# A change to a kernel

A Trainium2 kernel in Tile for eight cores. Each change is traced through the code before it is run; then its result is given, and at the end why.

## The inputs

From the reference program:

~~~python
kernel_name = 'mk_cond_resid_d1_seqx_r4_586c96'
~~~

The reference program's inputs, by name, type and shape, before any split over the cores:

~~~text
x: bfloat16 [128, 64, 1024]
cond_512: bfloat16 [128, 128]
L0_cond_weights: bfloat16 [4, 64, 64, 3]
L0_cond_biases: bfloat16 [4, 64]
L0_cond_mod_w: bfloat16 [4, 64, 128]
L0_cond_mod_b: bfloat16 [4, 64]
~~~

## The kernel

This version passes the check below.

~~~python
from concourse import mybir
import concourse.bass as bass
from concourse.libnrt import ArmIdentity
from concourse.kernels.custom_comms.operand import get_peer_info
from concourse.masks import make_identity
ET = mybir.EngineType
AF = mybir.ActivationFunctionType
OP = mybir.AluOpType
BF = mybir.dt.bfloat16
F32 = mybir.dt.float32
CHIP = [list(range(8))]
NPAIR = 8
NB = 2 * NPAIR
def input_shard_spec():
    return {"x": (("core_a", "core_b", "hbm"), None, None), "cond_512": (("core_a", "core_b", "hbm"), None)}
def kernel(tc, ins, outs):
    nc = tc.nc
    x, cond = ins["x"], ins["cond_512"]
    wts, bia, mw, mb = ins["L0_cond_weights"], ins["L0_cond_biases"], ins["L0_cond_mod_w"], ins["L0_cond_mod_b"]
    out = outs[0]
    mm = nc.tensor.matmul
    V, A, P = nc.vector, nc.scalar, nc.gpsimd
    xv = x[:, :, :].rearrange("(j s) c l -> (s c) j l", s=2)
    ov = out[:, :, :].rearrange("(k j s) c l -> s j c k l", k=8, s=2)
    pa = {ArmIdentity(k, n=128).logical: ArmIdentity(k, n=128).pa for k in range(128)}
    LO, HI = slice(0, 64), slice(64, 128)
    HALF = (LO, HI)
    with tc.sbuf_pool(name="cst", bufs=1) as cst, tc.sbuf_pool(name="wk", bufs=4) as wk, \
            tc.psum_pool(name="ps", bufs=1) as ps, \
            tc.manual_schedule(engines={ET.PE, ET.Activation, ET.DVE}):
        BUFS = {"l1": 2, "h": 1, "lt": 1, "z": 2, "m": 2}
        def psum(tag):
            return ps.tile([128, 512], F32, name="ps_" + tag, tag=tag, bufs=BUFS[tag])
        def sb(shape, name, dt=BF):
            return cst.tile(shape, dt, name=name)
        WN = sb([128, 2, 192], "WN")
        CN = sb([16, 128], "CN")
        MW = sb([128, 2, 128], "MW")
        MBI = sb([4, 2, 64], "MBI")
        X = sb([128, NPAIR, 1024], "X")
        wsrc = wts[:, :, :, :].rearrange("(m a) o i k -> (a o) m (i k)", a=2)
        nc.sync.dma_start(out=MW[:], in_=mw[:, :, :].rearrange("(a l) i s -> (l i) a s", l=2))
        nc.sync.dma_start(out=CN[:], in_=cond[:, :])
        nc.sync.dma_start(out=WN[:], in_=wsrc)
        nc.sync.dma_start(out=MBI[:, 0, :], in_=mb[:, :])
        nc.sync.dma_start(out=MBI[:, 1, :], in_=bia[:, :])
        nc.sync.dma_start(out=X[:, 0, :], in_=xv[:, 0, :])
        nc.sync.dma_start(out=X[:, 1, :], in_=xv[:, 1, :])
        nc.sync.dma_start(out=X[:, 2:5, :], in_=xv[:, 2:5, :])
        nc.sync.dma_start(out=X[:, 5:8, :], in_=xv[:, 5:8, :])
        WNv = WN[:, :, :].rearrange("p l (i k) -> p l k i", k=3)
        def wt(l, k):
            return WNv[HALF[l % 2], l // 2, k, :]
        WZ = sb([128, 512], "WZ")
        EPS = sb([128, 1], "EPS", F32)
        DUM = sb([128, 1], "DUM", F32)
        V.memset(EPS[:], 576e-8)
        V.memset(WZ[:], 0.0)
        A.activation(DUM[:], EPS[:], AF.Sqrt)
        pwarm = psum("z")
        def filler(dst, n, cols=512):
            for _ in range(n):
                mm(dst[:, 0:cols], WZ[:, 0:128], WZ[:, 0:cols], start=True, stop=True)
        filler(pwarm, 4)
        filler(pwarm, 1, 96)
        I1 = sb([128, 128], "I1")
        make_identity(nc, I1[:])
        I2 = sb([128, 64], "I2")
        ISS = sb([128, 3, 64], "ISS")
        P1B = sb([128, 5, 64], "P1B")
        P2 = sb([128, 3, 64], "P2")
        P3O = sb([128, 4, 64], "P3O")
        G4 = sb([128, 4, 64], "G4")
        P3F = sb([128, 6, 64], "P3F")
        K2N = sb([64, 6, 64], "K2N")
        HSB = [sb([128, 6, 64], f"HS{q}") for q in range(3)]
        XBS = sb([128, NPAIR, 2, 10], "XBS")
        Y1B = sb([64, NPAIR, 2, 2, 8], "Y1B")
        Y2B = sb([128, NPAIR, 2, 2, 8], "Y2B")
        Y3B = sb([128, NPAIR, 2, 2, 10], "Y3B")
        for t in (P1B, G4, *HSB):
            V.memset(t[:], 0.0)
        for t in (XBS, Y1B, Y2B, Y3B, P3F):
            P.memset(t[:], 0.0)
        V.tensor_tensor(I2[:], I1[:, 0:64], I1[:, 64:128], OP.add)
        for q, v in enumerate((.25, .75, .25)):
            V.tensor_scalar(ISS[:, q, :], I2[:], v, None, OP.mult)
        def fir(dst, l, order, k, h):
            w = HALF[l % 2]
            q, c = (((0, 0), (1, 1), (1, 0)), ((0, 1), (0, 0), (1, 1)))[order[h]][k]
            mm(dst[HALF[h], q * 64:q * 64 + 128], wt(l, k), ISS[w, c:c + 2, :].rearrange("p q o -> p (q o)"),
               start=(k == 0), stop=(k == 2), skip_group_check=True)
        S = sb([128, 4, 16], "S", F32)
        S2 = sb([128, 4, 16], "S2")
        E1 = sb([128, 16], "E1", F32)
        E2 = sb([128, 16], "E2", F32)
        E3 = sb([128, 16], "E3", F32)
        B1 = sb([128, 16], "B1", F32)
        B2 = sb([128, 16], "B2")
        Q2 = sb([128, 16], "Q2")
        BN = sb([128, 4, 16], "BN")
        S1P = sb([128, NPAIR], "S1P", F32)
        D4P = sb([128, NPAIR], "D4P", F32)
        NR = sb([128, 4, 16], "NR", F32)
        D = sb([128, 4, 16], "D", F32)
        MT = sb([128, 272], "MT")
        SQ = sb([128, 2, 192], "SQ")
        WS = sb([128, 2, 64], "WS")
        BC = sb([128, 8], "BC", F32)
        SQv = SQ[:, :, :].rearrange("p l (i k) -> p l k i", k=3)
        pt = psum("z")
        mm(pt[:, 0:128], MW[:, 0, :], I1[:], start=True, stop=True)
        mm(pt[:, 128:256], MW[:, 1, :], I1[:], start=True, stop=True)
        mm(pt[:, 256:272], CN[:], I1[0:16, 0:16], start=True, stop=True)
        A.activation(MT[:], pt[:, 0:272], AF.Copy)
        V.tensor_tensor(SQ[:], WN[:], WN[:], OP.mult)
        fill = psum("l1")
        filler(fill, 1)
        filler(fill, 1, 192)
        psS, psT = psum("m"), psum("l1")
        for l in (2, 0, 1, 3):
            for h in range(2):
                mm((psT if l == 2 else psS)[HALF[h], l * 16:l * 16 + 16], MT[:, l * 64:l * 64 + 64], MT[:, 256:272], start=True, stop=True)
        for h in range(2):
            mm(psS[HALF[h], 32:48], MT[:, 128:192], MT[:, 256:272], start=True, stop=True)
        pbi = psum("h")
        for q in range(2):
            for h in range(2):
                mm(pbi[HALF[h], 4 * q:4 * q + 4], MBI[:, q, :], I1[0:4, 0:4], start=True, stop=True)
        V.tensor_copy(BC[:], pbi[:, 0:8])
        filler(fill, 1, 512)
        A.activation(S2[:, 2, :], psT[:, 32:48], AF.Square, bias=BC[:, 2:3])
        V.tensor_tensor(S[:], psS[:, 0:64].rearrange("p (l b) -> p l b", l=4), BC[:, 0:4].unsqueeze(2).broadcast_to([128, 4, 16]), OP.add)
        for s in range(2):
            P.tensor_copy(S1P[HALF[s], :], S[HALF[s], 0, s::2])
        P.tensor_tensor(E2[:], S[:, 1, :], S[:, 2, :], OP.mult)
        P.tensor_scalar(B2[:], S[:, 2, :], BC[:, 5:6], 2.0, OP.mult, OP.mult)
        P.tensor_scalar(Q2[:], S[:, 2, :], BC[:, 5:6], 0.25, OP.mult, OP.mult)
        B2M = sb([128, 16, 2, 6], "B2M")
        P.tensor_copy(B2M[:], B2[:].unsqueeze(2).unsqueeze(3).broadcast_to([128, 16, 2, 6]))
        P.tensor_tensor(B2M[LO, :, 0, 0], B2[LO, :], Q2[LO, :], OP.subtract)
        P.tensor_tensor(B2M[HI, :, 1, 5], B2[HI, :], Q2[HI, :], OP.subtract)
        V.tensor_tensor(S2[:, 0:2, :], S[:, 0:2, :], S[:, 0:2, :], OP.mult)
        V.tensor_tensor(S2[:, 3, :], S[:, 3, :], S[:, 3, :], OP.mult)
        pq, pg = psum("m"), psum("lt")
        pw = psum("z")
        for l in range(2):
            for k in range(3):
                for h in range(2):
                    mm(pw[HALF[h], l * 64:l * 64 + 64], SQv[HALF[h], l, k, :], I2[HALF[h], :], start=(k == 0), stop=(k == 2))
        A.activation(WS[:, :, :].rearrange("p l o -> p (l o)"), pw[:, 0:128], AF.Copy)
        p0, p3o = psum("l1"), psum("h")
        kp = ((0, 1), (None, 0), (2, None), (1, 2))
        def raw0(k, h):
            mm(p0[HALF[h], k * 64:k * 64 + 64], wt(0, k), I2[LO, :], start=True, stop=True)
        def raw2(q, h):
            k = kp[q][h]
            mm(p3o[HALF[h], q * 64:q * 64 + 64], wt(2, k or 0), (WZ[LO, 0:64] if k is None else I2[LO, :]), start=True, stop=True)
        for k in range(3):
            for h in range(2):
                fir(pq, 1, (0, 1), k, h)
                raw2(k, 1 - h)
        for h in range(2):
            raw2(3, h)
        for k in range(3):
            for h in range(2):
                raw0(k, h)
        A.activation(P3O[:, :, :].rearrange("p k o -> p (k o)"), p3o[:, 0:256], AF.Copy)
        def demod(ls, tag):
            psD = psum(tag)
            for l in ls:
                for h in range(2):
                    mm(psD[HALF[h], l * 16:l * 16 + 16], WS[HALF[l % 2], l // 2, :], S2[HALF[l % 2], l, :], start=True, stop=True)
            sel = slice(ls[0], ls[-1] + 1, 2)
            A.activation(NR[:, sel, :], psD[:, 0:64].rearrange("p (l b) -> p l b", l=4)[:, sel, :], AF.Sqrt, bias=EPS[:])
        A20 = wk.tile([128, 3, 64], BF, name="A2")
        V.tensor_scalar(A20[:, :, :].rearrange("p k o -> p (k o)"), pq[:, 0:192], S[:, 1, 0:1], S[:, 2, 0:1], OP.mult, OP.mult)
        demod((2,), "z")
        demod((1, 3), "m")
        demod((0,), "z")
        for k in range(3):
            for h in range(2):
                fir(pg, 3, (1, 0), k, h)
        pf = psum("z")
        for n, (t, q) in enumerate(((0, 0), (3, 0), (1, 1), (2, 1))):
            mm(pf[HI, t * 64:t * 64 + 192], ISS[HI, q, :], WNv[HI, 0, :, :], start=(n == 0), stop=(n == 3), skip_group_check=True)
            if n < 3:
                mm(pf[LO, n * 64:n * 64 + 64], wt(2, n), I2[LO, :], start=True, stop=True)
        A.activation(P2[:, :, :].rearrange("p k o -> p (k o)"), pq[:, 0:192], AF.Copy)
        A.activation(G4[LO, 1:4, :].rearrange("p k o -> p (k o)"), pg[LO, 0:192], AF.Copy, scale=.5)
        A.activation(G4[HI, 0:3, :].rearrange("p k o -> p (k o)"), pg[HI, 0:192], AF.Copy, scale=.5)
        A.activation(K2N[:, :, :].rearrange("p k o -> p (k o)"), pf[HI, 0:384], AF.Copy)
        A.activation(P3F[LO, 2:5, :].rearrange("p k o -> p (k o)"), pf[LO, 0:192], AF.Copy)
        A.activation(P3F[HI, 1:4, :].rearrange("p k o -> p (k o)"), pf[LO, 0:192], AF.Copy)
        def stage_w1(j):
            P1S = wk.tile([128, 5, 64], BF, name="P1S")
            V.tensor_scalar(P1S[:, :, :].rearrange("p k o -> p (k o)"), P1B[:, :, :].rearrange("p k o -> p (k o)"), S1P[:, j:j + 1], None, OP.mult)
            return P1S
        def stage_l1(j, P1S, pl=None, segs=((0, 511),)):
            pl = pl or [psum("l1"), psum("l1")]
            for lo, n in segs:
                for d in range(4):
                    for s in range(2):
                        mm(pl[s][:, lo:lo + n], P1S[HALF[s], d:d + 2, :].rearrange("p k o -> p (k o)"), X[HALF[s], j, d + 2 * lo:d + 2 * lo + 2 * n - 1:2],
                           start=(d == 0), stop=(d == 3), skip_group_check=True)
            return pl
        def stage_a2(b, eng=V):
            A2 = wk.tile([128, 3, 64], BF, name="A2")
            eng.tensor_scalar(A2[:, :, :].rearrange("p k o -> p (k o)"), P2[:, :, :].rearrange("p k o -> p (k o)"), E2[:, b:b + 1], None, OP.mult)
            return A2
        def stage_h(b, A2):
            ph = psum("h")
            a = A2[:, :, :].rearrange("p k o -> p (k o)")
            mm(ph[:, 0:192], P3O[:, 2:4, :].rearrange("p k o -> p (k o)"), a, start=True, stop=False, skip_group_check=True)
            mm(ph[:, 64:256], P3O[:, 0:2, :].rearrange("p k o -> p (k o)"), a, start=False, stop=True, skip_group_check=True)
            return ph
        def stage_hs(b, ph):
            A.activation(HSB[b % 3][:, 1:5, :].rearrange("p k o -> p (k o)"), ph[:, 0:256], AF.Copy, scale=E3[:, b:b + 1])
        def stage_c(b):
            pc = psum("lt")
            g = G4[:, :, :].rearrange("p k o -> p (k o)")
            for q in range(5):
                mm(pc[:, q * 64:q * 64 + 256], HSB[b % 3][:, 4 - q:6 - q, :].rearrange("p k o -> p (k o)"), g, start=(q == 0), stop=(q == 4), skip_group_check=True)
            return pc
        def stage_lt(b, pc, split=False):
            LT = wk.tile([128, 8, 64], BF, name="LT")
            lt = LT[:, :, :].rearrange("p k o -> p (k o)")
            if split:
                for q in range(2):
                    A.activation(lt[:, q * 256:q * 256 + 256], pc[:, q * 256:q * 256 + 256], AF.Copy)
            else:
                A.activation(lt, pc[:], AF.Copy)
            return LT
        def stage_y(b, pl):
            Y1 = wk.tile([128, 512], BF, name="Y1")
            A.activation(Y1[:, 0:511], pl[b % 2][:, 0:511], AF.Identity, scale=E1[:, b:b + 1], bias=B1[:, b:b + 1])
            return Y1
        def stage_xz(j):
            XZ = wk.tile([128, 1024], BF, name="XZ")
            V.tensor_scalar(XZ[:, 4:1020], X[:, j, 4:1020], BZ[:, j:j + 1], None, OP.add)
            return XZ
        def stage_z(b, LT, Y1, XZ):
            j, s = divmod(b, 2)
            r = HALF[s]
            pz = psum("z")
            for e in range(4):
                mm(pz[:, 0:508], LT[:, 2 * e:2 * e + 2, :].rearrange("p k o -> p (k o)"), Y1[:, e:e + 508], start=(e == 0), stop=(e == 3))
            for par, rr in ((1, LO), (0, HI)):
                c = slice(4 + par, 1019 + par, 2)
                V.scalar_tensor_tensor(O[r, j, c], pz[rr, 0:508], D4P[r, j:j + 1], XZ[r, c], OP.mult, OP.add)
        O = sb([128, NPAIR, 1024], "O")
        OE = sb([64, 520], "OE")
        BZ = sb([128, NPAIR], "BZ", F32)
        def boundary(j0, j1, eng=V):
            n = j1 - j0
            b0, b1 = 2 * j0, 2 * j1
            jj = slice(j0, j1)
            sp = S1P[:, jj].unsqueeze(2).broadcast_to([128, n, 8])
            eng.tensor_tensor(XBS[:, jj, 0, 2:10], X[:, jj, 0:8], sp, OP.mult)
            eng.tensor_tensor(XBS[:, jj, 1, 0:8], X[:, jj, 1016:1024], sp, OP.mult)
            yield
            for s in range(2):
                p1 = psum("m" if s == 0 or j0 else "h")
                r = HALF[s]
                w = n * 16
                pv = p1[0:64, 0:w].rearrange("p (j a k) -> p j a k", j=n, a=2)
                for k in range(3):
                    for a in range(2):
                        mm(pv[:, :, a, :], P1B[r, k + 1, :], XBS[r, jj, a, k:k + 8], start=(k == 0 and a == 0), stop=False, skip_group_check=True)
                mm(p1[0:64, 0:w], I1[r, s * 64:s * 64 + 64], BN[r, 0, b0 + s:b1:2].unsqueeze(2).broadcast_to([64, n, 16]),
                   start=False, stop=True, skip_group_check=True)
                for a, q in ((0, 1), (1, 0)):
                    V.tensor_tensor(Y1B[:, jj, s, a, q:q + 7], pv[:, :, a, q:q + 7], E1[0:64, b0 + s:b1:2].unsqueeze(2).broadcast_to([64, n, 7]), OP.mult)
            yield
            p2 = psum("m")
            w = n * 24
            y1 = Y1B[:, jj, :, :, :].rearrange("p j s a k -> p (j s a) k")
            for d, t in ((0, 4), (1, 2), (2, 0)):
                mm(p2[:, 0:w], K2N[:, t:t + 2, :].rearrange("p k o -> p (k o)"), y1[:, :, d:d + 6], start=(d == 0), stop=(d == 2))
            bb = slice(b0, b1)
            Y2T = wk.tile([128, 2 * n, 12], BF, name=f"Y2T{j0}")
            V.tensor_tensor(Y2T[:], p2[:, 0:w].rearrange("p (b c) -> p b c", b=2 * n), E2[:, bb].unsqueeze(2).broadcast_to([128, 2 * n, 12]), OP.mult)
            y2 = Y2B[:, jj, :, :, :].rearrange("p j s a k -> p (j s) a k")
            V.tensor_tensor(y2[:, :, :, 1:7], Y2T[:, :, :].rearrange("p b (a k) -> p b a k", a=2), B2M[:, bb], OP.add)
            yield
            p3 = psum("m")
            y2m = Y2B[:, jj, :, :, :].rearrange("p j s a k -> p (j s a) k")
            for d in range(3):
                mm(p3[:, 0:w], P3F[:, 2 * d:2 * d + 2, :].rearrange("p k o -> p (k o)"), y2m[:, :, d:d + 6], start=(d == 0), stop=False)
            mm(p3[:, 0:w], I1[:], BN[:, 2, bb].unsqueeze(2).broadcast_to([128, 2 * n, 12]), start=False, stop=True)
            p3v = p3[:, 0:w].rearrange("p (b a k) -> p b a k", b=2 * n, a=2)
            y3 = Y3B[:, jj, :, :, :].rearrange("p j s a k -> p (j s) a k")
            for h in range(2):
                r = HALF[h]
                V.tensor_tensor(y3[r, :, :, 2 - h:8 - h], p3v[r], E3[r, bb].unsqueeze(2).unsqueeze(3).broadcast_to([64, 2 * n, 2, 6]), OP.mult)
            yield
            p4 = psum("m")
            p4v = p4[:, 0:n * 8].rearrange("p (j a k) -> p j a k", j=n, a=2)
            for s in range(2):
                r = HALF[s]
                for a, q in ((0, 0), (1, 2)):
                    for m in range(4):
                        mm(p4v[r, :, a, :], G4[:, m, :], Y3B[:, jj, s, a, q + m:q + m + 4], start=(m == 0 and a == 0), stop=False, skip_group_check=True)
                mm(p4[r, 0:n * 8], I1[:, 0:64], BN[:, 3, b0 + s:b1:2].unsqueeze(2).broadcast_to([128, n, 8]), start=False, stop=True, skip_group_check=True)
            ZB = wk.tile([128, n, 8], F32, name=f"ZB{j0}")
            V.tensor_tensor(ZB[:], p4[:, 0:n * 8].rearrange("p (j k) -> p j k", j=n), D4P[:, jj].unsqueeze(2).broadcast_to([128, n, 8]), OP.mult)
            if j0 == 0:
                V.tensor_tensor(OE[:, 0:4], ZB[LO, 0, 0:4], X[LO, 0, 0:4], OP.add)
                V.tensor_tensor(OE[:, 516:520], ZB[LO, 0, 4:8], X[LO, 0, 1020:1024], OP.add)
            V.tensor_tensor(O[:, jj, 0:4], ZB[:, :, 0:4], X[:, jj, 0:4], OP.add)
            V.tensor_tensor(O[:, jj, 1020:1024], ZB[:, :, 4:8], X[:, jj, 1020:1024], OP.add)
        a2s, w1s, xz, ys, lts, pls = {}, {}, {}, {}, {}, {}
        early, late = boundary(0, 2, P), boundary(2, NPAIR)
        next(early)
        V.tensor_copy(P1B[:, 1:4, :].rearrange("p k o -> p (k o)"), p0[:, 0:192])
        D0 = sb([128, 1], "D0", F32)
        V.reciprocal(D0[:], NR[:, 2, 0:1])
        w1s[0] = stage_w1(0)
        ph = stage_h(0, A20)
        P.tensor_scalar(BN[:, 2, :], NR[:, 2, :], BC[:, 6:7], None, OP.mult)
        P.tensor_scalar(BN[:, 3, :], NR[:, 3, :], BC[:, 7:8], None, OP.mult)
        pls[0] = stage_l1(0, w1s[0], segs=((127, 259),))
        V.tensor_scalar(HSB[0][:, 1:5, :].rearrange("p k o -> p (k o)"), ph[:, 0:256], S[:, 3, 0:1], D0[:], OP.mult, OP.mult)
        V.reciprocal(D[:, 2:4, :].rearrange("p l b -> p (l b)"), NR[:, 2:4, :].rearrange("p l b -> p (l b)"))
        V.tensor_tensor(E3[:], D[:, 2, :], S[:, 3, :], OP.mult)
        for s in range(2):
            P.tensor_copy(D4P[HALF[s], :], D[HALF[s], 3, s::2])
        V.reciprocal(D[:, 0:2, :].rearrange("p l b -> p (l b)"), NR[:, 0:2, :].rearrange("p l b -> p (l b)"))
        V.tensor_tensor(E1[:], D[:, 0, :], D[:, 1, :], OP.mult)
        V.tensor_scalar(B1[:], D[:, 1, :], BC[:, 4:5], None, OP.mult)
        P.tensor_scalar(BN[:, 0, :], NR[:, 0, :], BC[:, 4:5], None, OP.mult)
        a2s[1] = stage_a2(1, P)
        ys[0] = wk.tile([128, 512], BF, name="Y1")
        A.activation(ys[0][:, 127:386], pls[0][0][:, 127:386], AF.Identity, scale=E1[:, 0:1], bias=B1[:, 0:1])
        pb = psum("m")
        for d in range(2):
            mm(pb[:, 0:16], P3O[:, 2 * d:2 * d + 2, :].rearrange("p k o -> p (k o)"), B2[:], start=(d == 0), stop=False)
        mm(pb[:, 0:16], I1[:], BN[:, 2, :], start=False, stop=True)
        Y3I = sb([128, 16], "Y3I")
        V.tensor_tensor(Y3I[:], pb[:, 0:16], E3[:], OP.mult)
        pc = stage_c(0)
        lts[0] = stage_lt(0, pc, split=True)
        pb2 = psum("m")
        for s in range(2):
            for m in range(4):
                mm(pb2[HALF[s], 0:8], G4[:, m, :], Y3I[:, s::2], start=(m == 0), stop=False)
            mm(pb2[HALF[s], 0:8], I1[:, 0:64], BN[:, 3, s::2], start=False, stop=True)
        V.tensor_tensor(BZ[:], pb2[:, 0:8], D4P[:], OP.mult)
        XZ0 = sb([128, 1600], "XZ0")
        V.tensor_scalar(XZ0[:, 4:1020], X[:, 0, 4:1020], BZ[:, 0:1], None, OP.add)
        xz[0] = XZ0
        def zmm(dst, lo, n):
            for e in range(4):
                mm(dst, lts[0][:, 2 * e:2 * e + 2, :].rearrange("p k o -> p (k o)"), ys[0][:, e + lo:e + lo + n], start=(e == 0), stop=(e == 3))
        def ends(t):
            return t[:, 0:512].rearrange("p (a q) -> p a q", a=4)[:, ::3, 0:127]
        next(early)
        pz = psum("z")
        zmm(pz[:, 0:252], 128, 252)
        for par, rr in ((1, LO), (0, HI)):
            c = slice(260 + par, 763 + par, 2)
            V.scalar_tensor_tensor(O[LO, 0, c], pz[rr, 0:252], D4P[LO, 0:1], XZ0[LO, c], OP.mult, OP.add)
        stage_l1(0, w1s[0], pls[0], segs=((0, 127), (386, 125)))
        A.activation(ends(ys[0]), ends(pls[0][0]), AF.Identity, scale=E1[:, 0:1], bias=B1[:, 0:1])
        stage_hs(1, stage_h(1, a2s[1]))
        a2s[2] = stage_a2(2)
        next(early)
        pz = psum("z")
        zmm(pz[:, 0:128], 0, 128)
        zmm(pz[:, 128:256], 380, 128)
        for par, rr in ((1, LO), (0, HI)):
            V.scalar_tensor_tensor(OE[:, 4 + par:516 + par].rearrange("p (a q) -> p a q", a=2)[:, :, 0:256:2],
                                   pz[rr, 0:256].rearrange("p (a q) -> p a q", a=2), D4P[LO, 0:1],
                                   XZ0[LO, 4 + par:1524 + par].rearrange("p (a q) -> p a q", a=2)[:, :, 0:256:2], OP.mult, OP.add)
        next(early)
        ys[1] = stage_y(1, pls[0])
        lts[1] = stage_lt(1, stage_c(1))
        next(early, None)
        stage_hs(2, stage_h(2, a2s[2]))
        w1s[1] = stage_w1(1)
        a2s[3] = stage_a2(3)
        stage_z(1, lts[1], ys[1], xz[0])
        pls[1] = stage_l1(1, w1s[1])
        ys[2] = stage_y(2, pls[1])
        for b in range(1, NB):
            j = b // 2
            next(late, None)
            if b + 1 < NB:
                lts[b + 1] = stage_lt(b + 1, stage_c(b + 1))
            if b + 2 < NB:
                stage_hs(b + 2, stage_h(b + 2, a2s[b + 2]))
            if b + 3 < NB:
                a2s[b + 3] = stage_a2(b + 3)
            if b % 2 == 0 and j + 1 < NPAIR:
                pls[j + 1] = stage_l1(j + 1, w1s[j + 1])
            if b % 2 == 1 and j + 1 < NPAIR:
                xz[j + 1] = stage_xz(j + 1)
                if j + 2 < NPAIR:
                    w1s[j + 2] = stage_w1(j + 2)
            if b + 2 < NB:
                ys[b + 2] = stage_y(b + 2, pls[(b + 2) // 2])
            next(late, None)
            if b > 1:
                stage_z(b, lts[b], ys[b], xz[j])
        R = sb([128, NPAIR, 7, 1024], "R")
        RE = sb([64, 7, 520], "RE")
        chunks = [(LO, 0)] + [(HALF[s], j) for j in range(NPAIR - 1) for s in range(2)] + [(slice(0, 128), NPAIR - 1)]
        MID, EA, EB = slice(260, 764), slice(0, 260), slice(764, 1024)
        with tc.collective(replica_groups=CHIP, shared_outs=[R[:], RE[:]], sems=len(chunks)) as cc:
            for arm in tc.SwitchCoreId([ET.Pool, ET.SP], n=128):
                rank = arm.logical % 8
                base = arm.logical - rank
                if rank != 0:
                    p = get_peer_info(arm.pa, pa[base])
                    def send(dst, src, n):
                        cc.remote_dma(dst, src, remote_sem=cc.sems[n], pid=p.peer_pid, routing_id=p.peer_routing_id, dma_engine_mask=p.peer_dma_mask)
                    for n, (r, j) in enumerate(chunks):
                        if n == 0:
                            send(R[LO, 0, rank - 1, MID], O[LO, 0, MID], 0)
                        elif n == 1:
                            send(RE[:, rank - 1, :], OE[:], 1)
                        else:
                            send(R[r, j, rank - 1, :], O[r, j, :], n)
                else:
                    cc.wait_entry_barrier(synchronizes=[R[:], RE[:]])
                    inc = sum(bin(get_peer_info(pa[base + q], arm.pa).peer_dma_mask).count("1") for q in range(1, 8))
                    st = nc.sync.dma_start
                    for n, (r, j) in enumerate(chunks):
                        if n == 0:
                            st(out=ov[0, 0, :, 0, MID], in_=O[LO, 0, MID])
                            cc.wait_inc(cc.sems[n], inc, acquire=[R[LO, 0, :, MID]])
                            st(out=ov[0, 0, :, 1:8, MID], in_=R[LO, 0, :, MID])
                        elif n == 1:
                            for c, e in ((EA, slice(0, 260)), (EB, slice(260, 520))):
                                st(out=ov[0, 0, :, 0, c], in_=OE[:, e])
                            cc.wait_inc(cc.sems[n], inc, acquire=[RE[:]])
                            for c, e in ((EA, slice(0, 260)), (EB, slice(260, 520))):
                                st(out=ov[0, 0, :, 1:8, c], in_=RE[:, :, e])
                        else:
                            halves = [s for s in range(2) if r in (HALF[s], slice(0, 128))]
                            for s in halves:
                                st(out=ov[s, j, :, 0, :], in_=O[HALF[s], j, :])
                            cc.wait_inc(cc.sems[n], inc, acquire=[R[r, j, :, :]])
                            for s in halves:
                                st(out=ov[s, j, :, 1:8, :], in_=R[HALF[s], j, :, :])
~~~

## The check

Each version is built for the chip and then run in the instruction-level simulator with its race detector on. The run must end, and the outputs must be finite and agree with the reference within bounds. A version can fail by a data race, a semaphore race, a deadlock, NaN or inf, wrong values, a read of memory that it has not written, or a refusal by the build. The simulator fills memory that was never written with NaN and refuses most reads of bytes that still belong to an earlier tile. Tile gives a tile its slot at its first write; tiles of one tag take their slots in the order in which the code first writes them, while other ready work may be reordered; a deadlock over slots is found when the kernel is built.

## Change 1, to the kernel above

~~~diff
--- before.py
+++ after.py
@@ -95,7 +95,6 @@
         E1 = sb([128, 16], "E1", F32)
         E2 = sb([128, 16], "E2", F32)
         E3 = sb([128, 16], "E3", F32)
-        B1 = sb([128, 16], "B1", F32)
         B2 = sb([128, 16], "B2")
         Q2 = sb([128, 16], "Q2")
         BN = sb([128, 4, 16], "BN")
@@ -106,49 +105,43 @@
         MT = sb([128, 272], "MT")
         SQ = sb([128, 2, 192], "SQ")
         WS = sb([128, 2, 64], "WS")
-        BC = sb([128, 8], "BC", F32)
+        BC = sb([128, 4], "BC", F32)
+        S2T = sb([128, 16], "S2T")
+        WS2 = sb([64, 64], "WS2")
+        NR2 = sb([128, 1], "NR2", F32)
+        BN0 = sb([128, 16], "BN0", F32)
         SQv = SQ[:, :, :].rearrange("p l (i k) -> p l k i", k=3)
         pt = psum("z")
         mm(pt[:, 0:128], MW[:, 0, :], I1[:], start=True, stop=True)
         mm(pt[:, 128:256], MW[:, 1, :], I1[:], start=True, stop=True)
         mm(pt[:, 256:272], CN[:], I1[0:16, 0:16], start=True, stop=True)
         A.activation(MT[:], pt[:, 0:272], AF.Copy)
-        V.tensor_tensor(SQ[:], WN[:], WN[:], OP.mult)
+        V.tensor_tensor(SQ[:, 1, :], WN[:, 1, :], WN[:, 1, :], OP.mult)
+        A.activation(SQ[:, 0, :], WN[:, 0, :], AF.Square)
         fill = psum("l1")
         filler(fill, 1)
-        filler(fill, 1, 192)
+        filler(fill, 1, 128)
         psS, psT = psum("m"), psum("l1")
+        for h in range(2):
+            mm(psT[HALF[h], 0:16], MBI[:, 0, :], I1[0:4, 2:3].broadcast_to([4, 16]), start=True, stop=False)
+        for h in range(2):
+            mm(psS[HALF[h], 0:64], MBI[:, 0, :], I1[0:4, 0:4].unsqueeze(2).broadcast_to([4, 4, 16]), start=True, stop=False, skip_group_check=True)
+        for h in range(2):
+            mm(psT[HALF[h], 0:16], MT[:, 128:192], MT[:, 256:272], start=False, stop=True)
         for l in (2, 0, 1, 3):
             for h in range(2):
-                mm((psT if l == 2 else psS)[HALF[h], l * 16:l * 16 + 16], MT[:, l * 64:l * 64 + 64], MT[:, 256:272], start=True, stop=True)
+                mm(psS[HALF[h], l * 16:l * 16 + 16], MT[:, l * 64:l * 64 + 64], MT[:, 256:272], start=False, stop=(l == 3), skip_group_check=True)
+        pbi = psum("z")
         for h in range(2):
-            mm(psS[HALF[h], 32:48], MT[:, 128:192], MT[:, 256:272], start=True, stop=True)
-        pbi = psum("h")
-        for q in range(2):
-            for h in range(2):
-                mm(pbi[HALF[h], 4 * q:4 * q + 4], MBI[:, q, :], I1[0:4, 0:4], start=True, stop=True)
-        V.tensor_copy(BC[:], pbi[:, 0:8])
-        filler(fill, 1, 512)
-        A.activation(S2[:, 2, :], psT[:, 32:48], AF.Square, bias=BC[:, 2:3])
-        V.tensor_tensor(S[:], psS[:, 0:64].rearrange("p (l b) -> p l b", l=4), BC[:, 0:4].unsqueeze(2).broadcast_to([128, 4, 16]), OP.add)
+            mm(pbi[HALF[h], 0:4], MBI[:, 1, :], I1[0:4, 0:4], start=True, stop=True)
+        A.activation(S2T[:], psT[:, 0:16], AF.Square)
+        V.tensor_copy(S[:, :, :].rearrange("p l b -> p (l b)"), psS[:, 0:64])
+        V.tensor_copy(BC[:], pbi[:, 0:4])
         for s in range(2):
             P.tensor_copy(S1P[HALF[s], :], S[HALF[s], 0, s::2])
         P.tensor_tensor(E2[:], S[:, 1, :], S[:, 2, :], OP.mult)
-        P.tensor_scalar(B2[:], S[:, 2, :], BC[:, 5:6], 2.0, OP.mult, OP.mult)
-        P.tensor_scalar(Q2[:], S[:, 2, :], BC[:, 5:6], 0.25, OP.mult, OP.mult)
-        B2M = sb([128, 16, 2, 6], "B2M")
-        P.tensor_copy(B2M[:], B2[:].unsqueeze(2).unsqueeze(3).broadcast_to([128, 16, 2, 6]))
-        P.tensor_tensor(B2M[LO, :, 0, 0], B2[LO, :], Q2[LO, :], OP.subtract)
-        P.tensor_tensor(B2M[HI, :, 1, 5], B2[HI, :], Q2[HI, :], OP.subtract)
-        V.tensor_tensor(S2[:, 0:2, :], S[:, 0:2, :], S[:, 0:2, :], OP.mult)
-        V.tensor_tensor(S2[:, 3, :], S[:, 3, :], S[:, 3, :], OP.mult)
+        P.tensor_scalar(B2[:], S[:, 2, :], BC[:, 1:2], 2.0, OP.mult, OP.mult)
         pq, pg = psum("m"), psum("lt")
-        pw = psum("z")
-        for l in range(2):
-            for k in range(3):
-                for h in range(2):
-                    mm(pw[HALF[h], l * 64:l * 64 + 64], SQv[HALF[h], l, k, :], I2[HALF[h], :], start=(k == 0), stop=(k == 2))
-        A.activation(WS[:, :, :].rearrange("p l o -> p (l o)"), pw[:, 0:128], AF.Copy)
         p0, p3o = psum("l1"), psum("h")
         kp = ((0, 1), (None, 0), (2, None), (1, 2))
         def raw0(k, h):
@@ -156,42 +149,41 @@
         def raw2(q, h):
             k = kp[q][h]
             mm(p3o[HALF[h], q * 64:q * 64 + 64], wt(2, k or 0), (WZ[LO, 0:64] if k is None else I2[LO, :]), start=True, stop=True)
+        def pow2(dst, l, k):
+            mm(dst, SQv[HALF[l % 2], l // 2, k, :], I2[HALF[l % 2], :], start=(k == 0), stop=(k == 2))
         for k in range(3):
-            for h in range(2):
-                fir(pq, 1, (0, 1), k, h)
-                raw2(k, 1 - h)
-        for h in range(2):
-            raw2(3, h)
+            fir(pq, 1, (0, 1), k, 0)
+            raw2(k, 1)
+            fir(pq, 1, (0, 1), k, 1)
+            pow2(pbi[LO, 64:128], 2, k)
+        A.activation(WS2[:], pbi[LO, 64:128], AF.Copy)
+        pw = psum("z")
+        raw2(3, 1)
+        for q in range(4):
+            raw2(q, 0)
+            if q < 3:
+                pow2(pw[HI, 0:64], 1, q)
         for k in range(3):
-            for h in range(2):
-                raw0(k, h)
+            pow2(pw[LO, 0:64], 0, k)
+            pow2(pw[HI, 64:128], 3, k)
         A.activation(P3O[:, :, :].rearrange("p k o -> p (k o)"), p3o[:, 0:256], AF.Copy)
-        def demod(ls, tag):
-            psD = psum(tag)
-            for l in ls:
-                for h in range(2):
-                    mm(psD[HALF[h], l * 16:l * 16 + 16], WS[HALF[l % 2], l // 2, :], S2[HALF[l % 2], l, :], start=True, stop=True)
-            sel = slice(ls[0], ls[-1] + 1, 2)
-            A.activation(NR[:, sel, :], psD[:, 0:64].rearrange("p (l b) -> p l b", l=4)[:, sel, :], AF.Sqrt, bias=EPS[:])
+        for k in range(3):
+            pow2(pw[LO, 64:128], 2, k)
+        A.activation(WS[:, :, :].rearrange("p l o -> p (l o)"), pw[:, 0:128], AF.Copy)
+        for k in range(3):
+            raw0(k, 0)
+            fir(pg, 3, (1, 0), k, 0)
+            raw0(k, 1)
+            fir(pg, 3, (1, 0), k, 1)
         A20 = wk.tile([128, 3, 64], BF, name="A2")
         V.tensor_scalar(A20[:, :, :].rearrange("p k o -> p (k o)"), pq[:, 0:192], S[:, 1, 0:1], S[:, 2, 0:1], OP.mult, OP.mult)
-        demod((2,), "z")
-        demod((1, 3), "m")
-        demod((0,), "z")
-        for k in range(3):
-            for h in range(2):
-                fir(pg, 3, (1, 0), k, h)
-        pf = psum("z")
-        for n, (t, q) in enumerate(((0, 0), (3, 0), (1, 1), (2, 1))):
-            mm(pf[HI, t * 64:t * 64 + 192], ISS[HI, q, :], WNv[HI, 0, :, :], start=(n == 0), stop=(n == 3), skip_group_check=True)
-            if n < 3:
-                mm(pf[LO, n * 64:n * 64 + 64], wt(2, n), I2[LO, :], start=True, stop=True)
-        A.activation(P2[:, :, :].rearrange("p k o -> p (k o)"), pq[:, 0:192], AF.Copy)
-        A.activation(G4[LO, 1:4, :].rearrange("p k o -> p (k o)"), pg[LO, 0:192], AF.Copy, scale=.5)
-        A.activation(G4[HI, 0:3, :].rearrange("p k o -> p (k o)"), pg[HI, 0:192], AF.Copy, scale=.5)
-        A.activation(K2N[:, :, :].rearrange("p k o -> p (k o)"), pf[HI, 0:384], AF.Copy)
-        A.activation(P3F[LO, 2:5, :].rearrange("p k o -> p (k o)"), pf[LO, 0:192], AF.Copy)
-        A.activation(P3F[HI, 1:4, :].rearrange("p k o -> p (k o)"), pf[LO, 0:192], AF.Copy)
+        V.tensor_tensor(S2[:], S[:], S[:], OP.mult)
+        V.tensor_copy(P1B[:, 1:4, :].rearrange("p k o -> p (k o)"), p0[:, 0:192])
+        psD2 = psum("z")
+        for h in range(2):
+            mm(psD2[HALF[h], 0:1], WS2[:], S2T[LO, 0:1], start=True, stop=True)
+        A.activation(NR2[:], psD2[:, 0:1], AF.Sqrt, bias=EPS[:])
+        psD = psum("m")
         def stage_w1(j):
             P1S = wk.tile([128, 5, 64], BF, name="P1S")
             V.tensor_scalar(P1S[:, :, :].rearrange("p k o -> p (k o)"), P1B[:, :, :].rearrange("p k o -> p (k o)"), S1P[:, j:j + 1], None, OP.mult)
@@ -206,7 +198,11 @@
             return pl
         def stage_a2(b, eng=V):
             A2 = wk.tile([128, 3, 64], BF, name="A2")
-            eng.tensor_scalar(A2[:, :, :].rearrange("p k o -> p (k o)"), P2[:, :, :].rearrange("p k o -> p (k o)"), E2[:, b:b + 1], None, OP.mult)
+            a, p = A2[:, :, :].rearrange("p k o -> p (k o)"), P2[:, :, :].rearrange("p k o -> p (k o)")
+            if eng is A:
+                A.activation(a, p, AF.Copy, scale=E2[:, b:b + 1])
+            else:
+                eng.tensor_scalar(a, p, E2[:, b:b + 1], None, OP.mult)
             return A2
         def stage_h(b, A2):
             ph = psum("h")
@@ -227,13 +223,13 @@
             lt = LT[:, :, :].rearrange("p k o -> p (k o)")
             if split:
                 for q in range(2):
-                    A.activation(lt[:, q * 256:q * 256 + 256], pc[:, q * 256:q * 256 + 256], AF.Copy)
+                    A.activation(lt[:, q * 256:q * 256 + 256], pc[:, q * 256:q * 256 + 256], AF.Copy, scale=E1[:, b:b + 1])
             else:
-                A.activation(lt, pc[:], AF.Copy)
+                A.activation(lt, pc[:], AF.Copy, scale=E1[:, b:b + 1])
             return LT
         def stage_y(b, pl):
             Y1 = wk.tile([128, 512], BF, name="Y1")
-            A.activation(Y1[:, 0:511], pl[b % 2][:, 0:511], AF.Identity, scale=E1[:, b:b + 1], bias=B1[:, b:b + 1])
+            A.activation(Y1[:, 0:511], pl[b % 2][:, 0:511], AF.Identity, bias=BN0[:, b:b + 1])
             return Y1
         def stage_xz(j):
             XZ = wk.tile([128, 1024], BF, name="XZ")
@@ -269,8 +265,8 @@
                         mm(pv[:, :, a, :], P1B[r, k + 1, :], XBS[r, jj, a, k:k + 8], start=(k == 0 and a == 0), stop=False, skip_group_check=True)
                 mm(p1[0:64, 0:w], I1[r, s * 64:s * 64 + 64], BN[r, 0, b0 + s:b1:2].unsqueeze(2).broadcast_to([64, n, 16]),
                    start=False, stop=True, skip_group_check=True)
-                for a, q in ((0, 1), (1, 0)):
-                    V.tensor_tensor(Y1B[:, jj, s, a, q:q + 7], pv[:, :, a, q:q + 7], E1[0:64, b0 + s:b1:2].unsqueeze(2).broadcast_to([64, n, 7]), OP.mult)
+                V.tensor_tensor(Y1B[:, jj, s, :, :].rearrange("p j a k -> p j (a k)")[:, :, 1:15], p1[0:64, 0:w].rearrange("p (j c) -> p j c", j=n)[:, :, 1:15],
+                                E1[0:64, b0 + s:b1:2].unsqueeze(2).broadcast_to([64, n, 14]), OP.mult)
             yield
             p2 = psum("m")
             w = n * 24
@@ -311,97 +307,117 @@
             V.tensor_tensor(O[:, jj, 1020:1024], ZB[:, :, 4:8], X[:, jj, 1020:1024], OP.add)
         a2s, w1s, xz, ys, lts, pls = {}, {}, {}, {}, {}, {}
         early, late = boundary(0, 2, P), boundary(2, NPAIR)
-        next(early)
-        V.tensor_copy(P1B[:, 1:4, :].rearrange("p k o -> p (k o)"), p0[:, 0:192])
-        D0 = sb([128, 1], "D0", F32)
-        V.reciprocal(D0[:], NR[:, 2, 0:1])
         w1s[0] = stage_w1(0)
         ph = stage_h(0, A20)
-        P.tensor_scalar(BN[:, 2, :], NR[:, 2, :], BC[:, 6:7], None, OP.mult)
-        P.tensor_scalar(BN[:, 3, :], NR[:, 3, :], BC[:, 7:8], None, OP.mult)
-        pls[0] = stage_l1(0, w1s[0], segs=((127, 259),))
+        pls[0] = [psum("l1"), psum("l1")]
+        for l in (2, 0, 1, 3):
+            for h in range(2):
+                mm(psD[HALF[h], l * 16:l * 16 + 16], WS[HALF[l % 2], l // 2, :], S2[HALF[l % 2], l, :], start=True, stop=True)
+        A.activation(NR[:, :, :].rearrange("p l b -> p (l b)"), psD[:, 0:64], AF.Sqrt, bias=EPS[:])
+        A.activation(G4[LO, 1:4, :].rearrange("p k o -> p (k o)"), pg[LO, 0:192], AF.Copy, scale=.5)
+        A.activation(G4[HI, 0:3, :].rearrange("p k o -> p (k o)"), pg[HI, 0:192], AF.Copy, scale=.5)
+        P.tensor_scalar(BN0[:], NR[:, 0, :], BC[:, 0:1], None, OP.mult)
+        P.tensor_tensor(BN[:], NR[:], BC[:].unsqueeze(2).broadcast_to([128, 4, 16]), OP.mult)
+        D0 = sb([128, 1], "D0", F32)
+        V.reciprocal(D0[:], NR2[:])
         V.tensor_scalar(HSB[0][:, 1:5, :].rearrange("p k o -> p (k o)"), ph[:, 0:256], S[:, 3, 0:1], D0[:], OP.mult, OP.mult)
-        V.reciprocal(D[:, 2:4, :].rearrange("p l b -> p (l b)"), NR[:, 2:4, :].rearrange("p l b -> p (l b)"))
+        next(early)
+        P.tensor_scalar(Q2[:], S[:, 2, :], BC[:, 1:2], 0.25, OP.mult, OP.mult)
+        B2M = sb([128, 16, 2, 6], "B2M")
+        P.tensor_copy(B2M[:], B2[:].unsqueeze(2).unsqueeze(3).broadcast_to([128, 16, 2, 6]))
+        P.tensor_tensor(B2M[LO, :, 0, 0], B2[LO, :], Q2[LO, :], OP.subtract)
+        P.tensor_tensor(B2M[HI, :, 1, 5], B2[HI, :], Q2[HI, :], OP.subtract)
+        stage_l1(0, w1s[0], pls[0], segs=((127, 259),))
+        A.activation(P2[:, :, :].rearrange("p k o -> p (k o)"), pq[:, 0:192], AF.Copy)
+        a2s[1] = stage_a2(1, A)
+        ys[0] = wk.tile([128, 512], BF, name="Y1")
+        A.activation(ys[0][:, 127:386], pls[0][0][:, 127:386], AF.Identity, bias=BN0[:, 0:1])
+        V.reciprocal(D[:, :, :].rearrange("p l b -> p (l b)"), NR[:, :, :].rearrange("p l b -> p (l b)"))
+        V.tensor_tensor(E1[:], D[:, 0, :], D[:, 1, :], OP.mult)
         V.tensor_tensor(E3[:], D[:, 2, :], S[:, 3, :], OP.mult)
         for s in range(2):
-            P.tensor_copy(D4P[HALF[s], :], D[HALF[s], 3, s::2])
-        V.reciprocal(D[:, 0:2, :].rearrange("p l b -> p (l b)"), NR[:, 0:2, :].rearrange("p l b -> p (l b)"))
-        V.tensor_tensor(E1[:], D[:, 0, :], D[:, 1, :], OP.mult)
-        V.tensor_scalar(B1[:], D[:, 1, :], BC[:, 4:5], None, OP.mult)
-        P.tensor_scalar(BN[:, 0, :], NR[:, 0, :], BC[:, 4:5], None, OP.mult)
-        a2s[1] = stage_a2(1, P)
-        ys[0] = wk.tile([128, 512], BF, name="Y1")
-        A.activation(ys[0][:, 127:386], pls[0][0][:, 127:386], AF.Identity, scale=E1[:, 0:1], bias=B1[:, 0:1])
+            V.tensor_copy(D4P[HALF[s], :], D[HALF[s], 3, s::2])
         pb = psum("m")
         for d in range(2):
             mm(pb[:, 0:16], P3O[:, 2 * d:2 * d + 2, :].rearrange("p k o -> p (k o)"), B2[:], start=(d == 0), stop=False)
         mm(pb[:, 0:16], I1[:], BN[:, 2, :], start=False, stop=True)
         Y3I = sb([128, 16], "Y3I")
         V.tensor_tensor(Y3I[:], pb[:, 0:16], E3[:], OP.mult)
-        pc = stage_c(0)
-        lts[0] = stage_lt(0, pc, split=True)
+        lts[0] = stage_lt(0, stage_c(0), split=True)
+        pf = psum("z")
+        for n, (t, q) in enumerate(((0, 0), (3, 0), (1, 1), (2, 1))):
+            mm(pf[HI, t * 64:t * 64 + 192], ISS[HI, q, :], WNv[HI, 0, :, :], start=(n == 0), stop=(n == 3), skip_group_check=True)
+            if n < 3:
+                mm(pf[LO, n * 64:n * 64 + 64], wt(2, n), I2[LO, :], start=True, stop=True)
+        next(early)
         pb2 = psum("m")
         for s in range(2):
             for m in range(4):
                 mm(pb2[HALF[s], 0:8], G4[:, m, :], Y3I[:, s::2], start=(m == 0), stop=False)
             mm(pb2[HALF[s], 0:8], I1[:, 0:64], BN[:, 3, s::2], start=False, stop=True)
+        w1s[1] = stage_w1(1)
         V.tensor_tensor(BZ[:], pb2[:, 0:8], D4P[:], OP.mult)
         XZ0 = sb([128, 1600], "XZ0")
-        V.tensor_scalar(XZ0[:, 4:1020], X[:, 0, 4:1020], BZ[:, 0:1], None, OP.add)
+        V.tensor_scalar(XZ0[:, 260:764], X[:, 0, 260:764], BZ[:, 0:1], None, OP.add)
         xz[0] = XZ0
         def zmm(dst, lo, n):
             for e in range(4):
                 mm(dst, lts[0][:, 2 * e:2 * e + 2, :].rearrange("p k o -> p (k o)"), ys[0][:, e + lo:e + lo + n], start=(e == 0), stop=(e == 3))
         def ends(t):
             return t[:, 0:512].rearrange("p (a q) -> p a q", a=4)[:, ::3, 0:127]
-        next(early)
+        stage_l1(0, w1s[0], pls[0], segs=((0, 127), (386, 125)))
+        hp = stage_h(1, a2s[1])
         pz = psum("z")
         zmm(pz[:, 0:252], 128, 252)
         for par, rr in ((1, LO), (0, HI)):
             c = slice(260 + par, 763 + par, 2)
             V.scalar_tensor_tensor(O[LO, 0, c], pz[rr, 0:252], D4P[LO, 0:1], XZ0[LO, c], OP.mult, OP.add)
-        stage_l1(0, w1s[0], pls[0], segs=((0, 127), (386, 125)))
-        A.activation(ends(ys[0]), ends(pls[0][0]), AF.Identity, scale=E1[:, 0:1], bias=B1[:, 0:1])
-        stage_hs(1, stage_h(1, a2s[1]))
+        A.activation(ends(ys[0]), ends(pls[0][0]), AF.Identity, bias=BN0[:, 0:1])
+        stage_hs(1, hp)
+        A.activation(K2N[:, :, :].rearrange("p k o -> p (k o)"), pf[HI, 0:384], AF.Copy)
+        A.activation(P3F[LO, 2:5, :].rearrange("p k o -> p (k o)"), pf[LO, 0:192], AF.Copy)
+        A.activation(P3F[HI, 1:4, :].rearrange("p k o -> p (k o)"), pf[LO, 0:192], AF.Copy)
+        V.tensor_scalar(XZ0[:, 4:260], X[:, 0, 4:260], BZ[:, 0:1], None, OP.add)
+        V.tensor_scalar(XZ0[:, 764:1020], X[:, 0, 764:1020], BZ[:, 0:1], None, OP.add)
         a2s[2] = stage_a2(2)
         next(early)
         pz = psum("z")
         zmm(pz[:, 0:128], 0, 128)
         zmm(pz[:, 128:256], 380, 128)
+        pc = stage_c(1)
+        ys[1] = stage_y(1, pls[0])
+        next(early)
         for par, rr in ((1, LO), (0, HI)):
             V.scalar_tensor_tensor(OE[:, 4 + par:516 + par].rearrange("p (a q) -> p a q", a=2)[:, :, 0:256:2],
                                    pz[rr, 0:256].rearrange("p (a q) -> p a q", a=2), D4P[LO, 0:1],
                                    XZ0[LO, 4 + par:1524 + par].rearrange("p (a q) -> p a q", a=2)[:, :, 0:256:2], OP.mult, OP.add)
-        next(early)
-        ys[1] = stage_y(1, pls[0])
-        lts[1] = stage_lt(1, stage_c(1))
+        lts[1] = stage_lt(1, pc)
+        stage_hs(2, stage_h(2, a2s[2]))
+        pls[1] = stage_l1(1, w1s[1])
         next(early, None)
-        stage_hs(2, stage_h(2, a2s[2]))
-        w1s[1] = stage_w1(1)
         a2s[3] = stage_a2(3)
-        stage_z(1, lts[1], ys[1], xz[0])
-        pls[1] = stage_l1(1, w1s[1])
-        ys[2] = stage_y(2, pls[1])
+        ys[2], ys[3] = stage_y(2, pls[1]), None
         for b in range(1, NB):
             j = b // 2
-            next(late, None)
+            if b > 1:
+                next(late, None)
             if b + 1 < NB:
                 lts[b + 1] = stage_lt(b + 1, stage_c(b + 1))
+            stage_z(b, lts[b], ys[b], xz[j])
+            if b == 1:
+                ys[3] = stage_y(3, pls[1])
             if b + 2 < NB:
                 stage_hs(b + 2, stage_h(b + 2, a2s[b + 2]))
             if b + 3 < NB:
                 a2s[b + 3] = stage_a2(b + 3)
             if b % 2 == 0 and j + 1 < NPAIR:
                 pls[j + 1] = stage_l1(j + 1, w1s[j + 1])
+                ys[b + 2], ys[b + 3] = stage_y(b + 2, pls[j + 1]), stage_y(b + 3, pls[j + 1])
             if b % 2 == 1 and j + 1 < NPAIR:
                 xz[j + 1] = stage_xz(j + 1)
                 if j + 2 < NPAIR:
                     w1s[j + 2] = stage_w1(j + 2)
-            if b + 2 < NB:
-                ys[b + 2] = stage_y(b + 2, pls[(b + 2) // 2])
             next(late, None)
-            if b > 1:
-                stage_z(b, lts[b], ys[b], xz[j])
         R = sb([128, NPAIR, 7, 1024], "R")
         RE = sb([64, 7, 520], "RE")
         chunks = [(LO, 0)] + [(HALF[s], j) for j in range(NPAIR - 1) for s in range(2)] + [(slice(0, 128), NPAIR - 1)]
~~~

### Trace

1. Hunks in order.
- `B1` is dropped; `BC` shrinks to 4 columns; `S2T`, `WS2`, `NR2`, `BN0` are new.
- `SQ` is split over V and A.
- The modulation bias goes into PSUM through matmuls from `MBI[:, 0, :]`. `pbi` moves from tag "h" to "z" and also holds layer 2's squared sum.
- The `pw`, `raw2`, `raw0` and `fir` matmuls are reordered; `demod` is replaced by `psD2` (z) and `psD` (m).
- `stage_a2` gains an ACT form; `E1` moves from `stage_y` to `stage_lt`, with `BN0` as the bias.
- In `boundary`, two V multiplies become one.
- The prologue is reordered (`pf`, `P2`, `K2N`, `P3F`, `XZ0`, the `early` steps).
- In the loop, `stage_z` comes earlier, `ys` is made in pairs, and `late` starts half a trip later.

2. Are the seeded accumulations right? `psT[HALF[h], 0:16]` opens with lhsT `MBI[:, 0, :]` [4,64] and rhs `I1[0:4, 2:3]` broadcast to [4,16], giving mb[2,i] in all 16 columns; `MT[:, 128:192]` then adds with start=False. For `psS`, rhs [4,4,16] puts mb[l,i] in columns 16l to 16l+15, and the four l matmuls add. The Trainium skill's PSUM page says a start clears the bank over only the quadrants written; LO and HI are quadrants 0-1 and 2-3, so the h=1 start leaves h=0's bits alone. No further start hits `psS` or `psT`. `S` and `S2T` hold the former values.

3. Does `pbi` lose anything? Its bias columns 0:4 are finished groups. `pow2(pbi[LO, 64:128], 2, k)` starts later and clears bits, not data. `V.tensor_copy(BC[:], pbi[:, 0:4])` precedes it in the code, so Tile orders the PE write after that read. V reaches it after the copy of `psS`, which needs only earlier matmuls, so there is no cycle.

4. Layout of `pw`. Formerly layer 2m+a sat in HALF[a], columns 64m. Now layer 1 is HI 0:64, layer 0 LO 0:64, layer 3 HI 64:128, layer 2 LO 64:128: the same map. In HI, layer 1 completes (q=0..2) before layer 3 starts; in LO, layer 0 completes before layer 2. No open group is cleared. `raw2` covers (0,1),(1,1),(2,1),(3,1) and (0..3,0), all eight, before the `P3O` read.

5. New demodulation. `WS2` (64 partitions) with `S2T[LO, 0:1]` gives layer 2, sample 0 in both halves, so `NR2` equals the old `NR[:, 2, 0:1]`, and `D0` inverts it. `psD` takes all layers from the whole of `S2`, written by `V.tensor_tensor(S2[:], S[:], S[:], OP.mult)`; columns 0:64 are all written before the Sqrt. `BN` spans four layers using `BC` columns 0..3, which were 4..7; `BC[:, 1:2]` replaces 5:6. These agree.

6. Does moving `E1` change the sum? The old Y1 was E1·p + D1·b0. The new one is p + NR0·b0, and LT is multiplied by E1 = D0·D1 per partition. LT is the stationary operand, so its partition is the contraction index, the same as Y1's. E1·NR0·b0 = D1·b0, so the product matches. Every LT passes through `stage_lt`, split or whole, and all three Y1 writers use `BN0`. `E1` is formed on V before `lts[0]`, and `BN0` on P before `ys[0]`. The boundary path still multiplies by `E1` itself.

7. Boundary multiply: (a=0, k=1..7) and (a=1, k=0..6) flatten to 1..7 and 8..14, which is `1:15`. That is the old set.

8. Slots of tag "z" (2): pwarm, pt, pbi, pw, psD2, pf, pz, pz. pbi reuses pwarm; pw waits for `MT`; psD2 waits for `BC` and `WS2`; pf waits for `WS`; the first pz waits for `NR2`; the second has a slot at the latest after `K2N` and both `P3F` reads. Could those reads sit behind something on ACT that needs the second pz? ACT before them has `ends` and `stage_hs(1, hp)`, whose matmuls precede both pz uses or stand between. No cycle.

9. Tag "m" (2): psS, pq, psD, pb, p1(s=0), pb2, p2, p3, p4. pb can take the slot of psD, free after the Sqrt; pq is freed by `A20` and `P2`. `P2` precedes pb and waits for earlier PE work, for `A20` and for the ACT ops on `pg` and `psD`. pb2 waits for `Y3I`, p2 for Y1B. Tag "h" (1): p3o, ph, p1(s=1), hp. p1 waits for the V write of `HSB[0]`, hp for Y1B; each stands earlier. Tag "lt": pg is freed by the two `G4` copies before `stage_c(0)`; `stage_c(1)` follows `lts[0]`.

10. Tag "l1" (2): fill, psT, p0, then the two of `pls[0]`, freed by `S2T` and the `P1B` copy. `pls[1]` needs the `ends` read and `ys[1]`, both earlier. At b=1 `ys[3]` is made; at b=2 `pls[2]` needs `ys[2]` and `ys[3]`. At b=12 `ys[14]`, `ys[15]` are made; b=14 makes none. All sixteen exist.

11. Tag "Y1" has four slots. At b=2 `ys[4]`, `ys[5]` reuse ys0 and ys1, whose last readers are the `zmm` calls and `stage_z(1)`, now at b=1. At b=4 `ys[6]`, `ys[7]` reuse 2 and 3, read at b=2 and b=3. Since `stage_z(b)` stands before that pair, the ring closes. `A2` and `LT` rings reuse entries already consumed.

12. Reads before writes? `XZ0` is written 260:764, then 4:260 and 764:1020; the middle op reads 260..763, the OE op 4..259 and 764..1019. `ys[0]` middle is 127..385 and `zmm` reads 128..382; the ends write 0..126 and 384..510 before `zmm` at 0 and 380. `early` runs five times: step 3 follows `K2N` and `B2M`, step 4 follows `P3F`, step 5 has `D4P` and `G4`. `late` runs at the end of b=1, twice in b=2 and twice in b=3: all five.

13. Operand rules: P touches only SBUF (`NR`, `BC`, `S`, `B2`). ACT's `scale=E2[:, b:b + 1]` is an fp32 [128,1] pointer. `D4P` on V is SBUF to SBUF. SBUF growth is under 300 bytes per partition. No line still names `B1` or `demod`.

14. No fault stands. The riskiest new access is the second `pz` in "z" behind the delayed `pf` readers, closed by `P3F[HI, 1:4, :]` being copied before `zmm(pz[:, 0:128], 0, 128)`; next is the `E1` move, closed by step 6. The residual doubt is a check on the open `psT` groups, though the code interleaves the halves on separate quadrants. The forecast is a pass.

Verdict before the run: it passes the check (chance of passing: 87 in 100).

### Result

The version failed with a data race.

~~~text
concourse.bass_interp.WorkerRaceCondition: Worker process crashed during simulation: 1 (exit code 1), 2 (exit code 1), 3 (exit code 1), 4 (exit code 1), 5 (exit code 1), 6 (exit code 1), 7 (exit code 1), 8 (exit code 1)
Worker 1 raised bass_rust.PsumBankConflict: PSUM bank conflict (core 0): PE WRITE(ps_m_278) and the earlier PE WRITE(ps_m_278) both use PSUM bank 4, partitions 0-31, and nothing orders them: the earlier instruction is PE instruction #148 and engine PE is only synchronized with PE instructions through #110. PSUM collision: two Tensor Engine matmuls from different row tiles (stationary operands at SBUF partitions 0 and 64, tiling mode 64x64) write the same PSUM bank quadrant (partitions 0-63 and 0-63) without ordering. The PE array runs different row tiles of one tiling mode concurrently; on trn [cut]
Prior Instruction I-291 :  PE Matmult out=[dt.float32@ps_m_278_set:[[512, 64], [1, 16]]] in=[dt.bfloat16@S2_166_set:[[64, 64], [1, 16]], dt.bfloat16@WS_179_set:[[128, 64], [1, 64]]] start_tensor_calc=True stop_tensor_calc=True tile_size=(64, 64) tile_position=(0, 0) ldweights=False  layer=timed_kernel
Current Instruction I-293 :  PE Matmult out=[dt.float32@ps_m_278_set+16:[[512, 64], [1, 16]]] in=[dt.bfloat16@S2_166_set+4112:[[64, 64], [1, 16]], dt.bfloat16@WS_179_set+8192:[[128, 64], [1, 64]]] start_tensor_calc=True stop_tensor_calc=True tile_size=(64, 64) tile_position=(64, 0) ldweights=False  layer=timed_kernel
Prior Instruction Traceback:
File "kernel.py", line 315, in kernel
mm(psD[HALF[h], l * 16:l * 16 + 16], WS[HALF[l % 2], l // 2, :], S2[HALF[l % 2], l, :], start=True, stop=True)
~~~

## Trying a fix

Two Tensor Engine writes to `ps_m_278` meet in bank 4, partitions 0-63. Prior I-291 reads `WS` and `S2` at partition 0: layer 0, `h` = 0. Current I-293 reads `S2` at +4112 = 64*64+16 and `WS` at +8192 = 64*128: layer 1, `h` = 0. Order (2, 0, 1, 3) thus switches from row tile 0 to 64 in one `psD`; queue order does not serialize them. The former `demod` split even and odd layers over tiles; the change's single `psD` set this off. The message is cut after "on trn". A repair must separate row tiles by bank. Tag "z" fits: its next slot is `pw`'s, already read for `WS`. `pw`, `pf` and `psD2` pair each output quadrant with one row half, so need no mending.

~~~diff
--- before.py
+++ after.py
@@ -184,5 +184,5 @@
             mm(psD2[HALF[h], 0:1], WS2[:], S2T[LO, 0:1], start=True, stop=True)
         A.activation(NR2[:], psD2[:, 0:1], AF.Sqrt, bias=EPS[:])
-        psD = psum("m")
+        psD, psDO = psum("m"), psum("z")
         def stage_w1(j):
             P1S = wk.tile([128, 5, 64], BF, name="P1S")
@@ -313,6 +313,8 @@
         for l in (2, 0, 1, 3):
             for h in range(2):
-                mm(psD[HALF[h], l * 16:l * 16 + 16], WS[HALF[l % 2], l // 2, :], S2[HALF[l % 2], l, :], start=True, stop=True)
-        A.activation(NR[:, :, :].rearrange("p l b -> p (l b)"), psD[:, 0:64], AF.Sqrt, bias=EPS[:])
+                mm((psDO if l % 2 else psD)[HALF[h], l * 16:l * 16 + 16], WS[HALF[l % 2], l // 2, :], S2[HALF[l % 2], l, :], start=True, stop=True)
+        for q, pd in enumerate((psD, psDO)):
+            sel = slice(q, 4, 2)
+            A.activation(NR[:, sel, :], pd[:, 0:64].rearrange("p (l b) -> p l b", l=4)[:, sel, :], AF.Sqrt, bias=EPS[:])
         A.activation(G4[LO, 1:4, :].rearrange("p k o -> p (k o)"), pg[LO, 0:192], AF.Copy, scale=.5)
         A.activation(G4[HI, 0:3, :].rearrange("p k o -> p (k o)"), pg[HI, 0:192], AF.Copy, scale=.5)
~~~

Layers 0 and 2 write `psD` from row tile 0, layers 1 and 3 write `psDO` from row tile 64, and each Sqrt reads only written columns. The "z" order becomes `pw`, `psD2`, `psDO`, `pf`, `pz`: `pf` waits for `NR2`, the first `pz` for the second Sqrt, both earlier, so no slot cycle appears. The pools still hold eight banks. The main risk is a later fault of the large reordering that the early stop hid. Chance of passing: 86 in 100.

The patched version passed the check.

The pass confirms that no unordered pair of row tiles was left and that no slot cycle, NaN or wrong value appeared; the patched version was not run on a chip. The patch cures the fault: `psD` receives only row tile 0 and `psDO` only row tile 64. Separate banks are one repair, not the only one as the try had it: a synchronization that makes the second row tile's write wait for the first one's completion would also satisfy the rule. It gives up the single tile and the single Sqrt, and shifts the "z" slots, so `pf` now waits for `NR2`.

## Why change 1 failed

The Trainium skill's PSUM page gives the rule: different row tiles of one tiling mode may not write one bank and quadrant without ordering, and disjoint columns do not help. Before the change, `demod((2,), "z")`, `demod((1, 3), "m")` and `demod((0,), "z")` kept the parities in separate banks.

A chip can meet the fault too (not run there): the page reports error 1004 at four or more fp32 columns, and these write 16.

The trace in hindsight. Step 5 was incomplete. Its values hold, and "`psD` takes all layers from the whole of `S2`" is true, but it checked only columns, coverage and values and left out which SBUF partitions the stationary operand came from. `HALF[l % 2]` on the operands beside `HALF[h]` on the output is what had to be listed: l = 2, 0, 1, 3 gives LO, LO, HI, HI into the same `psD[LO]`. The removed `demod` grouping by parity was the printed hint.

Step 4 had the same gap with a harmless result: for `pw` it checked the column map and the cleared bits, not the row tiles. Step 13's operand rules left out row tiles. Step 14 is false: a fault did stand, and the riskiest new access was the shared `psD`, not the second `pz`.

To carry over. When a change merges matmul groups into one PSUM tile, list for each matmul the start partition of its stationary operand and its output quadrant. Two row tiles of one tiling mode reaching one bank and quadrant need ordering, even on disjoint columns.
